# A change to a kernel

A Trainium2 kernel in raw Bass. Each change is traced through the code before it is run; then its result is given, and at the end why.

## The inputs

From the reference program:

~~~python
kernel_name = 'mk_gnn_resnorm_d1_gnn_r16_6e1e0a'
~~~

The reference program's inputs, by name, type and shape:

~~~text
x: float32 [3125, 128]
src: int32 [103125]
dst: int32 [103125]
L0_gnn_Wq1: float32 [128, 512]
L0_gnn_bq1: float32 [512]
L0_gnn_Wk1: float32 [128, 512]
L0_gnn_bk1: float32 [512]
L0_gnn_Wv1: float32 [128, 512]
L0_gnn_bv1: float32 [512]
L0_gnn_Ws1: float32 [128, 512]
L0_gnn_bs1: float32 [512]
L0_gnn_Wq2: float32 [512, 256]
L0_gnn_bq2: float32 [256]
L0_gnn_Wk2: float32 [512, 256]
L0_gnn_bk2: float32 [256]
L0_gnn_Wv2: float32 [512, 256]
L0_gnn_bv2: float32 [256]
L0_gnn_Ws2: float32 [512, 128]
L0_gnn_bs2: float32 [128]
~~~

## The kernel

This version passes the check below. Parts that the changes do not touch are left out, as marked.

~~~python
from contextlib import ExitStack
import concourse.bass as bass
import concourse.mybir as mybir
F32 = mybir.dt.float32
F16 = mybir.dt.float16
BF16 = mybir.dt.bfloat16
I32 = mybir.dt.int32
ALU = mybir.AluOpType
ACT = mybir.ActivationFunctionType
AX = mybir.AxisListType
RMAX = bass.bass_isa.ReduceOp.max
N = 3125
TP = 125
NT = N // TP
C = 128
H1, H2 = 4, 2
E = 103125
CE = 125
NCH = E // CE
CG = 11
CP = NCH // CG
PT = 4
PW = PT * TP
PIECES = [(a, min(a + PW, N)) for a in range(0, N, PW)]
NP = len(PIECES)
EXP_PARTS = ((0, 1), (2, 3), (4, 5, 6))
LEAD = 5
ROW_SPLIT = ((0, 112), (112, TP))
SA = 5
SB = N // SA
NB = 2
WR = NB * TP
WD = WR // SA
NW = -(-N // (2 * WD)) * 2
HB = -(-SB // 2)
KF = 15
KF0, KF1 = 9, 5
ROWS_BY_ACT = (4, 9, 11, 13)
RING = 5
PAD = -1.0
BIG = 2.0 ** 100
SCALE = float(C) ** -0.5
TINY = 1e-30
NO_EDGE = 1e28
P_UP = 2.0 ** 14
V_UP = 2.0 ** 12
EXPONENT = 0x7F800000
INVERSE = 254 << 23
EPS_DENOM = 1e-16
EPS_NORM = 1e-5
def blocks_of(k):
    return [v for v, has in enumerate((k < KF0, k >= KF1)) if has]
def wait(eng, sem, value):
    if not (isinstance(value, int) and value <= 0):
        eng.wait_ge(sem, value)
def tiles_of(p):
    return range(PIECES[p][0] // TP, PIECES[p][1] // TP)
def build(nc, x, src, dst, Wq1, bq1, Wk1, bk1, Wv1, bv1, Ws1, bs1,
          Wq2, bq2, Wk2, bk2, Wv2, bv2, Ws2, bs2, out):
    mask_dram = nc.dram_tensor("mask_scratch", (NW * WD, N), F32, kind="Internal").ap()
    hT_dram = nc.dram_tensor("hT_scratch", (NT, C, H1 * TP), F32, kind="Internal").ap()
    with ExitStack() as ctx:
        def sb(name, shape, dt=F32):
            return ctx.enter_context(nc.sbuf_tensor(name, shape, dt))
        ident = sb("ident", [C, C])
        h_max = sb("h_max", [C, H1, NT, 1])
        xres = sb("xres", [TP, NT, C])
        with ExitStack() as lay:
            def sb1(name, shape, dt=F32):
                return lay.enter_context(nc.sbuf_tensor(name, shape, dt))
            layer1 = {
                "featT": sb1("xT", [C, NT, 1, TP]),
                "KT": sb1("KT1", [C, H1, 2, N], F16),
                "V": sb1("V1", [TP, NT, H1, 2, C], F16),
                "v_back": sb1("v_back1", [C, H1 * C]),
                "Wq": sb1("Wq1_sb", [C, 1, H1 * C]),
                "Ws": sb1("Ws1_sb", [C, 1, H1 * C]),
                "bq": sb1("bq1_sb", [C, H1]),
                "bs": sb1("bs1_sb", [TP, H1 * C]),
            }
            mask_and_projections(nc, x, src, dst, Wk1, bk1, Wv1, bv1, Wq1, bq1, Ws1, bs1, bs2,
                                 ident, xres, layer1, mask_dram)
            attention(nc, 1, H1, 1, layer1, mask_dram, ident, hT_dram=hT_dram, h_max=h_max)
        with ExitStack() as lay:
            def sb2(name, shape, dt=F32):
                return lay.enter_context(nc.sbuf_tensor(name, shape, dt))
            layer2 = {
                "featT": sb2("hT", [C, NT, H1, TP]),
                "KT": sb2("KT2", [C, H2, 2, N], F16),
                "V": sb2("V2", [TP, NT, H2, 2, C], F16),
                "v_back": sb2("v_back2", [C, H2 * C]),
                "Wq": sb2("Wq2_sb", [C, H1, H2 * C]),
                "Ws": sb2("Ws2_sb", [C, H1, C]),
                "bq": sb2("bq2_sb", [C, H2]),
            }
            y = sb2("y", [TP, NT, C])
            stats = sb2("stats", [TP, NT, 6])
            projections2(nc, Wk2, bk2, Wv2, bv2, Wq2, bq2, Ws2, layer2, hT_dram, h_max, ident)
            attention(nc, 2, H2, H1, layer2, mask_dram, ident, xres=xres, y=y, stats=stats)
            layer_norm(nc, y, stats, out)
class Scales:
    def __init__(self, nc, sb, sem, layer, H, KC, W, v_row, bias_cols, v_back, abs_w, up, bank, ident):
        self.nc, self.H, self.KC, self.W = nc, H, KC, W
        self.v_row, self.cols = v_row, bias_cols
        self.v_back, self.abs_w, self.bank, self.ident = v_back, abs_w, bank, ident
        self.top = sb(f"feature_max{layer}", [C, KC])
        self.top_b = sb(f"feature_max_b{layer}", [C, KC, C])
        self.abs_rows = sb(f"bias_rows{layer}", [C, 3, H * C])
        self.up = up
        names = ("abs_weights", "feature_bounds", "bounds_summed", "ratio", "root", "scales", "scale_columns", "scaled")
        (self.s_abs, self.s_top, self.s_bound, self.s_ratio, self.s_root, self.s_up, self.s_colp, self.s_scaled) = (
            sem(f"{n}_ready{layer}") for n in names)
    def magnitudes(self, act):
        for i in range(3):
            act.activation(self.abs_w[:, i, :, :], self.W[i][:, :, :], ACT.Abs).then_inc(self.s_abs, 1)
            act.activation(self.abs_rows[:, i, :], self.v_row[:, :] if i == 2 else self.abs_rows[:, i, :], ACT.Abs).then_inc(self.s_abs, 1)
    def root(self, act):
        act.wait_ge(self.s_ratio, 1)
        act.activation(self.up[:, 0, :], self.up[:, 0, :], ACT.Sqrt).then_inc(self.s_root, 1)
    def bounds(self, pe):
        pe.wait_ge(self.s_abs, 6)
        pe.wait_ge(self.s_top, 1)
        for i in range(3):
            for k in range(self.KC):
                last = pe.matmul(self.bank[i][:, 0:self.H * C], self.top_b[:, k, :], self.abs_w[:, i, k, :],
                                 start=k == 0, stop=k == self.KC - 1)
            last.then_inc(self.s_bound, 1)
    def columns(self, pe):
        pe.wait_ge(self.s_up, 1)
        for i in range(2):
            for h in range(self.H):
                n = i * self.H + h
                last = pe.matmul(self.bank[4][:, n:n + 1], self.up[0:1, i, h * C:(h + 1) * C], self.ident[0:1, 0:1],
                                 start=True, stop=True)
        last.then_inc(self.s_colp, 1)
    def largest(self, dve, link, features):
        link(dve.tensor_reduce(self.top[:, :], features, AX.XY, ALU.max, apply_absolute_value=True))
        dve.tensor_copy(self.top_b[:, :, :], self.top[:, :].unsqueeze(2).broadcast_to([C, self.KC, C])
                        ).then_inc(self.s_top, 1)
    def scale(self, dve, link):
        up, bound, H = self.up, self.abs_rows, self.H
        def power(to, of):
            link(dve.tensor_scalar(to.bitcast(I32), of.bitcast(I32), EXPONENT, None, ALU.bitwise_and))
        def inverse(to, of, sem=None):
            link(dve.tensor_scalar(to.bitcast(I32), of.bitcast(I32), -1, INVERSE, ALU.mult, ALU.add), sem)
        for i in range(3):
            dve.wait_ge(self.s_bound, i + 1)
            ins = dve.scalar_tensor_tensor(bound[:, i, :], self.bank[i][:, 0:H * C], TINY, bound[:, i, :], ALU.max, ALU.add)
        link(ins)
        power(up[:, 0, :], bound[:, 0, :])
        inverse(up[:, 0, :], up[:, 0, :])
        dve.tensor_tensor(up[:, 0, :], bound[:, 1, :], up[:, 0, :], ALU.mult).then_inc(self.s_ratio, 1)
        power(self.v_back[:, :], bound[:, 2, :])
        inverse(up[:, 2, :], self.v_back[:, :])
        dve.tensor_scalar(self.v_back[:, :], self.v_back[:, :], 1.0 / (V_UP * P_UP), None, ALU.mult)
        link(dve.tensor_scalar(up[:, 2, :], up[:, 2, :], V_UP, None, ALU.mult))
        dve.wait_ge(self.s_root, 1)
        power(up[:, 0, :], up[:, 0, :])
        inverse(up[:, 1, :], up[:, 0, :], self.s_up)
        for i in (0, 2, 1):
            w = self.W[i]
            factor = up[:, i, :].unsqueeze(1).broadcast_to([C, self.KC, H * C])
            dve.tensor_tensor(w[:, :, :], w[:, :, :], factor, ALU.mult).then_inc(self.s_scaled, 1)
        dve.tensor_tensor(self.v_row[:, :], self.v_row[:, :], up[:, 2, :], ALU.mult).then_inc(self.s_scaled, 1)
        dve.wait_ge(self.s_colp, 1)
        for i in range(2):
            b = self.cols[i]
            dve.tensor_tensor(b[:, :], b[:, :], self.bank[4][:, i * H:(i + 1) * H], ALU.mult).then_inc(self.s_scaled, 1)
        self.wait_scaled(dve)
    def wait_weights(self, eng):
        eng.wait_ge(self.s_scaled, 2)
    def wait_scaled(self, eng):
        eng.wait_ge(self.s_scaled, 6)
def mask_and_projections(nc, x, src, dst, Wk, bk, Wv, bv, Wq, bq, Ws, bs, bs2,
                         ident, xres, L, mask_dram):
    xT, KT, V = L["featT"], L["KT"], L["V"]
    with ExitStack() as ctx:
        def sb(name, shape, dt=F32):
            return ctx.enter_context(nc.sbuf_tensor(name, shape, dt))
        def sem(name):
            return ctx.enter_context(nc.semaphore(name))
        Wk_sb, Wv_sb = sb("Wk1_sb", [C, 1, H1 * C]), sb("Wv1_sb", [C, 1, H1 * C])
        bk_sb, bv_sb = sb("bk1_sb", [C, H1]), sb("bv1_sb", [C, H1 * C])
        work = sb("work", [C, 5 * 512])
        abs_w = work[:, 0:3 * H1 * C].rearrange("c (i k n) -> c i k n", i=3, k=1)
        k_now = work[:, 3 * H1 * C:].rearrange("c (i n) -> c i n", i=2)
        v_now = sb("v_now", [TP, 2, H1, C])
        bs2_sb = sb("bs2_sb", [TP, C])
        ends_i = sb("ends_i", [CP, 2, CG * CE], I32)
        ends_f = ends_i[:, :, :].bitcast(F32)
        digit = sb("digit", [CE, NCH])
        at_least = v_now[:, :, :, :].rearrange("p i h c -> p (i h c)")[:, 0:NCH]
        row_of, col_of = sb("row_of", [CE, NCH + KF]), sb("col_of", [CE, NCH + KF])
        dstE, srcE = row_of[:, 0:NCH], col_of[:, 0:NCH]
        rows, cols = sb("rows", [CE, WR], F16), sb("cols", [CE, 2 * HB], F16)
        base = sb("base", [CE, NW])
        hot = sb("hot", [C, RING * (WR + 2 * HB)], BF16)
        row_hot = hot[0:CE, 0:RING * WR].rearrange("e (r n) -> e r n", r=RING)
        col_hot = hot[0:CE, RING * WR:].rearrange("e (r n) -> e r n", r=RING)
        up = hot[:, 0:2 * 3 * H1 * C].bitcast(F32).rearrange("c (i n) -> c i n", i=3)
        zeros = sb("zeros", [1, HB], BF16)
        tiny, big = sb("tiny", [TP, 1]), sb("big", [TP, 1])
        none, log = (work[0:TP, n * NB * 2 * HB:(n + 1) * NB * 2 * HB].rearrange("p (v b) -> p v b", v=NB) for n in range(2))
        win = sb("win", [CP, NW, CG])
        chunk_id = sb("chunk_id", [CP, CG])
        dmin, dmax = sb("dmin", [CP, CG]), sb("dmax", [CP, CG])
        below, touch = (sb(n, [CP, NW, CG]) for n in ("below", "touch"))
        span, span_all = sb("span", [CP, 4, NW]), sb("span_all", [CP, 4, NW])
        excess = sb("excess", [1, 3, NW])
        minus_rel, row_diff = sb("minus_rel", [CE, 2, KF]), sb("row_diff", [CE, 3, WR], BF16)
        one = sb("one", [CE, 1])
        first_c, steps_f, ends_cum, zero_row = (sb(n, [1, NW]) for n in ("first_c", "steps_f", "ends_cum", "zero_row"))
        end_c = sb("end_c", [1, NW])
        steps_i = sb("steps_i", [1, NW], I32)
        starts_f, offs_f = sb("starts_f", [1, NW]), sb("offs_f", [1, NW])
        table = sb("table", [1, 3, NW], I32)
        first_i = sb("first_i", [1, NW], I32)
        most, few = sb("most", [1, 1]), sb("few", [1, 1], I32)
        banks = ctx.enter_context(nc.psum_tensor("mask_banks", [C, 8, 512], F32))
        bank = [banks[:, i, :] for i in range(5)]
        def counts(u, v):
            i = 2 * NB * u + 2 * v
            return banks[0:TP, i:i + 2, 0:HB]
        s_ends = [sem("dst_loaded"), sem("src_loaded")]
        s_x, s_wk, s_bias, s_late = (sem(n) for n in ("x_loaded", "weights_loaded", "bias_loaded", "late_loaded"))
        s_ident0, s_ident, s_const = sem("ident_zeroed"), sem("ident_ready"), sem("const_ready")
        s_dve = sem("dve_chain")
        s_xtp, s_xt = sem("xT_in_psum"), sem("xT_ready")
        s_kp, s_k = sem("key_in_psum"), sem("key_ready")
        s_vp, s_v = sem("value_in_psum"), sem("value_ready")
        s_ep, s_e = sem("ends_in_psum"), sem("ends_ready")
        s_span, s_all = sem("span_ready"), sem("span_reduced")
        s_table = sem("table_ready")
        s_hot, s_hot_free = sem("hot_ready"), sem("hot_free")
        s_rel, s_diff, s_row_act = sem("relative_rows_ready"), sem("row_difference_ready"), sem("rows_by_act_ready")
        s_cnt = sem("count_in_psum")
        s_none, s_log, s_masked = sem("none_ready"), sem("logarithm_ready"), sem("mask_ready")
        s_stored = [sem("mask_stored_even"), sem("mask_stored_odd")]
# ... lines 239 to 243 left out
        def rows_cut(k):
            return slice(blocks_of(k)[0] * TP, (blocks_of(k)[-1] + 1) * TP)
        def ends_in(eng, which, dram):
            eng.dma_start(ends_i[:, which, :], dram.rearrange("(p n) -> p n", p=CP)).then_inc(s_ends[which], 16)
        XG = 4
        x_groups = [range(a, min(a + XG, NT)) for a in range(0, NT, XG)]
        EG = 6
        e_groups = [(w, g, min(g + EG, CG)) for w in range(2) for g in range(0, CG, EG)]
        KB, VB, EB = (0, 1), (2, 3), (0, 1)
        with nc.Block() as block:
# ... lines 254 to 268 left out
            def _(act):
# ... lines 270 to 301 left out
                def evacuate(w, u, step):
                    v = step // 2
                    if step == 0:
                        act.wait_ge(s_cnt, w + 1)
                    if step % 2 == 0:
                        wait(act, s_stored[v], 16 * len(ROW_SPLIT) * w)
                        act.activation(log[:, v, :].rearrange("p (a b) -> p a b", a=2), counts(u, v), ACT.Ln,
                                       bias=tiny[:, 0:1]).then_inc(s_log, 1)
                    else:
                        act.activation(none[:, v, :].rearrange("p (a b) -> p a b", a=2), counts(u, v), ACT.Relu,
                                       bias=big[:, 0:1], scale=-BIG).then_inc(s_none, 1)
                NA = len(ROWS_BY_ACT)
                def row_difference(w, u, n):
                    k = ROWS_BY_ACT[n]
                    if n == 0:
                        act.wait_ge(s_rel, w + 1)
                    wait(act, s_row_act, NA * (w + 1) + max(n - 2, 0))
                    act.activation(row_diff[:, n % 3, rows_cut(k)], rows[:, rows_cut(k)], ACT.Square,
                                   bias=minus_rel[:, u, k:k + 1]).then_inc(s_diff, 1)
                def make_rows(w, u, n):
                    k = ROWS_BY_ACT[n]
                    act.wait_ge(s_diff, NA * w + n + 1)
                    act.wait_ge(s_hot_free, KF * w + k + 1)
                    act.activation(row_hot[:, k % RING, rows_cut(k)], row_diff[:, n % 3, rows_cut(k)], ACT.Relu,
                                   bias=one[:, 0:1], scale=-1.0).then_inc(s_row_act, 1)
                def first_rows(w, u):
                    row_difference(w, u, 0)
                    row_difference(w, u, 1)
                    make_rows(w, u, 0)
                def other_rows(w, u, last=None):
                    for n in range(1, NA + 1):
                        if last is not None and n <= 2 * NB:
                            evacuate(last, 1 - u, n - 1)
                        if n + 1 < NA:
                            row_difference(w, u, n + 1)
                        if n < NA:
                            make_rows(w, u, n)
# ... lines 339 to 377 left out
                def link(ins):
                    steps[0] += 1
                    ins.then_inc(s_digit, 1)
                    pool.wait_ge(s_digit, steps[0])
# ... lines 382 to 405 left out
            def _(dve):
                chain = [0]
                def link(ins, sem=None):
                    chain[0] += sem is None
                    ins.then_inc(sem or s_dve, 1)
                    dve.wait_ge(sem or s_dve, chain[0] if sem is None else 1)
                dve.memset(zeros[:, :], 0.0).then_inc(s_hot_free, RING)
                dve.memset(row_of[:, NCH:NCH + KF], PAD).then_inc(s_row_act, len(ROWS_BY_ACT))
                dve.memset(col_of[:, NCH:NCH + KF], PAD)
                dve.memset(zero_row[:, :], 0.0).then_inc(s_none, 2 * NB)
# ... lines 416 to 486 left out
                def one_hot(u, row, col, w):
                    dve.tensor_scalar(row_hot[:, u, :], rows[:, :], row, base[:, bass.ds(w, 1)],
                                      ALU.subtract, ALU.is_equal)
                    dve.tensor_scalar(col_hot[:, u, :], cols[:, :], col, None, ALU.is_equal).then_inc(s_hot, 1)
                is_few = dve.value_load(few[0:1, 0:1], min_val=0, max_val=1)
                with dve.If(is_few > 0):
                    with dve.Fori(0, NW // 2) as i:
                        for u in range(2):
# ... lines 495 to 497 left out
                            row_w, col_w = row_of[:, bass.ds(c0, KF)], col_of[:, bass.ds(c0, KF)]
                            dve.wait_ge(s_row_act, len(ROWS_BY_ACT) * w)
                            dve.tensor_scalar(minus_rel[:, u, :], row_w, base[:, bass.ds(w, 1)], -1.0,
                                              ALU.add, ALU.mult).then_inc(s_rel, 1)
                            for k in range(KF):
                                dve.wait_ge(s_hot_free, KF * w + k + 1)
                                if k not in ROWS_BY_ACT:
                                    cut = rows_cut(k)
                                    dve.tensor_scalar(row_hot[:, k % RING, cut], rows[:, cut], row_w[:, k:k + 1],
# ... lines 507 to 521 left out
            def _(pe):
# ... lines 523 to 555 left out
                def product(u, hot, blocks, k=None):
                    for v in blocks:
                        for a in range(2):
                            ins = pe.matmul(counts(u, v)[:, a, :], row_hot[:, hot, v * TP:(v + 1) * TP],
                                            col_hot[:, hot, a * HB:(a + 1) * HB], start=k == (0, KF1)[v], stop=False,
                                            skip_group_check=True)
                    ins.then_inc(s_hot_free, 1)
                def add_zeros(u, width, first):
                    for v in range(NB):
                        for a in range(2):
                            ins = pe.matmul(counts(u, v)[:, a, 0:width], zeros[:, 0:TP], zeros[:, 0:width], start=first,
                                            stop=not first, skip_group_check=True)
                    return ins
                is_few = pe.value_load(few[0:1, 0:1], min_val=0, max_val=1)
                with pe.If(is_few > 0):
                    with pe.Fori(0, NW // 2) as i:
                        for u in range(2):
                            w = 2 * i + u
                            pe.wait_ge(s_none, NB * w + NB)
                            for k in range(KF):
                                pe.wait_ge(s_hot, KF * w + k + 1)
                                if k in ROWS_BY_ACT:
                                    pe.wait_ge(s_row_act, len(ROWS_BY_ACT) * (w + 1) + ROWS_BY_ACT.index(k) + 1)
                                product(u, k % RING, blocks_of(k), k)
                            add_zeros(u, 1, False).then_inc(s_cnt, 1)
# ... lines 581 to 593 left out
def projections2(nc, Wk, bk, Wv, bv, Wq, bq, Ws, L, hT_dram, h_max, ident):
    hT, KT, V = L["featT"], L["KT"], L["V"]
    with ExitStack() as ctx:
        def sb(name, shape, dt=F32):
            return ctx.enter_context(nc.sbuf_tensor(name, shape, dt))
        def sem(name):
            return ctx.enter_context(nc.semaphore(name))
# ... lines 601 to 605 left out
        bank = [ctx.enter_context(nc.psum_tensor(f"proj_bank{i}", [C, 512], F32)) for i in range(5)]
# ... lines 607 to 616 left out
            def _(sp):
                sp.dma_start(Wk_sb[:, :, :], Wk.rearrange("(k c) n -> c k n", c=C)).then_inc(s_w, 16)
                sp.dma_start(L["Wq"][:, :, :], Wq.rearrange("(k c) n -> c k n", c=C)).then_inc(s_w, 16)
                sp.dma_start(Wv_sb[:, :, :], Wv.rearrange("(k c) n -> c k n", c=C)).then_inc(s_w, 16)
                for i, b in enumerate((bk, bq)):
                    sp.dma_start(scales.abs_rows[:, i, :], b.partition_broadcast(C)).then_inc(s_rows, 16)
                sp.dma_start(bv_sb[:, :], bv.partition_broadcast(C)).then_inc(s_rows, 16)
                for p in range(NP):
                    t0, t1 = tiles_of(p)[0], tiles_of(p)[-1] + 1
                    sp.dma_start(hT[:, t0:t1, :, :].rearrange("c t h n -> c t (h n)"),
                                 hT_dram[t0:t1].rearrange("t c n -> c t n")).then_inc(s_h[p], 16)
# ... lines 628 to 646 left out
            def _(pool):
                for t in range(NT):
                    pool.wait_ge(s_v, t + 1)
                    pool.tensor_copy(V[:, t, :, 0, :], v_now[:, t % 2, :, :]).then_inc(s_vhi, 1)
# ... lines 651 to 653 left out
                def link(ins, sem=None):
                    chain[0] += sem is None
                    ins.then_inc(sem or s_dve, 1)
                    dve.wait_ge(sem or s_dve, chain[0] if sem is None else 1)
# ... lines 658 to 660 left out
                def value_low(t):
                    dve.wait_ge(s_vhi, t + 1)
                    dve.tensor_tensor(V[:, t, :, 1, :], v_now[:, t % 2, :, :], V[:, t, :, 0, :], ALU.subtract).then_inc(s_vlo, 1)
# ... lines 664 to 700 left out
def attention(nc, layer, H, KC, L, mask_dram, ident, hT_dram=None, h_max=None, xres=None, y=None, stats=None):
    featT, KT, V, v_back, Wq, Ws, bq = (L[n] for n in ("featT", "KT", "V", "v_back", "Wq", "Ws", "bq"))
    W = H * C if layer == 1 else C
    with ExitStack() as ctx:
        def sb(name, shape, dt=F32):
            return ctx.enter_context(nc.sbuf_tensor(f"{name}_l{layer}", shape, dt))
        def bank(name):
            return ctx.enter_context(nc.psum_tensor(f"{name}_l{layer}", [C, 512], F32))
        def sem(name):
            return ctx.enter_context(nc.semaphore(f"{name}_l{layer}"))
        q_now = sb("q_now", [C, 2, TP])
        QT = sb("QT", [C, 2, 2, TP], F16)
# ... lines 713 to 726 left out
        S = [bank(f"score{i}") for i in range(3)]
        T = [bank(f"transposed{i}") for i in range(2)]
# ... lines 729 to 742 left out
        EP = len(EXP_PARTS)
        def over_tiles(eng, body):
            body(0, 0, 0)
            with eng.Fori(0, (NT - 3) // 2) as i:
                body(2 * i + 1, i, 1)
                body(2 * i + 2, i + 1, 0)
            body(NT - 2, (NT - 2) // 2, 1)
            body(NT - 1, (NT - 1) // 2, 0)
        def is_first(t):
            return isinstance(t, int) and t == 0
        def exists(t):
            return not isinstance(t, int) or t < NT
        def ahead(t, h, n):
            return t + (h + n) // H, (h + n) % H
        def score_bank(h, p):
            return S[(p + h % 2) % 3]
        def score_bank_back(h, p):
            banks = [(q + g) % 3 for g in range(2) for q in range(NP)]
            n = h % 2 * NP + p
            return next(d for d in range(1, len(banks)) if banks[n - d] == banks[n])
        def flip_bank(h, p):
            return T[(h * NP + p) % 2]
# ... lines 765 to 767 left out
                def load_mask(t, parity):
                    for r0, r1 in ROW_SPLIT:
                        sp.dma_start(mask[r0:r1, parity, :], mask_dram[bass.ds(t * TP + r0, r1 - r0), :]
                                     ).then_inc(s_mask[parity], 16)
                def store_rowsT(t):
                    sp.wait_ge(s_r, t + 1)
                    sp.dma_start(hT_dram[bass.ds(t, 1)].rearrange("a p n -> (a p) n"), rowsT[:, :]).then_inc(s_stored, 16)
                def tile(t, i, parity):
                    if exists(t + 2):
                        sp.wait_ge(s_masked, NP * H * (t + 1))
                        load_mask(t + 2, parity)
                    if layer == 1:
                        store_rowsT(t)
# ... lines 781 to 787 left out
                def query_parts(n, u):
                    pool.wait_ge(s_qs, n + 1).then_inc(s_pool_seen, 1)
                    pool.tensor_copy(QT[:, u, 0, :], q_now[:, u, :]).then_inc(s_qh, 1)
                    pool.wait_ge(s_qh, n + 1)
                    pool.tensor_tensor(QT[:, u, 1, :], q_now[:, u, :], QT[:, u, 0, :], ALU.subtract).then_inc(s_q, 1)
# ... lines 793 to 824 left out
                def query(n, h):
                    act.wait_ge(s_qp, n + 1)
                    act.activation(q_now[:, h % 2, :], B_q[:, 0:TP], ACT.Identity, bias=bq_s[:, h:h + 1],
                                   scale=SCALE).then_inc(s_qs, 1)
                def rows_transposed(t):
                    act.wait_ge(s_rp, t + 1)
                    wait(act, s_stored, 16 * t)
                    wait(act, s_top, t)
                    act.activation(rowsT[:, :], B_skip[:, 0:H * TP], ACT.Relu).then_inc(s_r, 1)
                def exponentials(s, h, c):
                    if c == 0:
                        act.wait_ge(s_max, s + 1)
                    e = prob[:, h % 2, PIECES[EXP_PARTS[c][0]][0]:PIECES[EXP_PARTS[c][-1]][1]]
                    act.activation(e, e, ACT.Exp, bias=neg_max[:, h % 2:h % 2 + 1],
                                   accum_out=total[:, h % 2, c:c + 1]).then_inc(s_exp, 1)
                def high_part(s, h, p):
                    a, b = PIECES[p]
                    act.wait_ge(s_tp, NP * s + p + 1)
                    wait(act, s_pv, NP * (s - 1) + p + 1)
                    act.activation(probT[:, p, 0, 0:b - a], flip_bank(h, p)[0:TP, 0:b - a], ACT.Copy,
                                   scale=P_UP).then_inc(s_hi, 1)
# ... lines 846 to 889 left out
                def low_part(s, h, p):
                    a, b = PIECES[p]
                    dve.wait_ge(s_hi, NP * s + p + 1)
                    dve.scalar_tensor_tensor(probT[:, p, 1, 0:b - a], flip_bank(h, p)[0:TP, 0:b - a], P_UP,
                                             probT[:, p, 0, 0:b - a], ALU.mult, ALU.subtract).then_inc(s_t, 1)
# ... lines 895 to 910 left out
                def value_sum(s, h):
                    dve.wait_ge(s_pv, NP * (s + 1))
                    wait(dve, s_out, s - 1)
                    dve.tensor_copy(summed[:, h % 2, :], O[0:TP, C:2 * C]).then_inc(s_low, 1)
                    dve.wait_ge(s_low, s + 1)
                    dve.tensor_tensor(summed[:, h % 2, :], O[0:TP, 0:C], summed[:, h % 2, :], ALU.add).then_inc(s_sum, 1)
                def largest_features(t):
                    dve.wait_ge(s_r, t + 1)
                    dve.tensor_reduce(h_max[:, :, bass.ds(t, 1), 0], rowsT[:, :].rearrange("c (k n) -> c k n", k=H),
                                      AX.X, ALU.max).then_inc(s_top, 1)
# ... lines 921 to 961 left out
                def query(n, t, h):
                    wait(pe, s_qs, n)
                    for k in range(KC):
                        last = pe.matmul(B_q[:, 0:TP], Wq[:, k, h * C:(h + 1) * C],
                                         featT[:, bass.ds(t, 1), k, :].rearrange("c a n -> c (a n)"),
                                         start=k == 0, stop=k == KC - 1)
                    last.then_inc(s_qp, 1)
                def scores(s, h, p):
                    if p == 0:
                        pe.wait_ge(s_q, s + 1)
                    a, b = PIECES[p]
                    wait(pe, s_masked, NP * s + p + 1 - score_bank_back(h, p))
                    parts = ((0, 0), (0, 1), (1, 0))
                    for n, (i, j) in enumerate(parts):
                        last = pe.matmul(score_bank(h, p)[0:TP, 0:b - a], QT[:, h % 2, i, :], KT[:, h, j, a:b],
                                         start=n == 0, stop=n == len(parts) - 1)
                    last.then_inc(s_score, 1)
                def skip_product(t):
                    pe.wait_ge(s_feat, t + 1)
                    if layer == 1:
                        wait(pe, s_r, t)
                    else:
                        wait(pe, s_skip, t)
                    for k in range(KC):
                        last = pe.matmul(B_skip[0:TP, 0:W], feat_now[:, k, :], Ws[:, k, :], start=k == 0, stop=k == KC - 1)
                    last.then_inc(s_sp, 1)
                def rows_transposed(t):
                    pe.wait_ge(s_out, H * (t + 1))
                    for h in range(H):
                        last = pe.transpose(B_skip[:, h * TP:(h + 1) * TP], rows[:, h * C:(h + 1) * C], ident[0:TP, 0:TP])
                    last.then_inc(s_rp, 1)
                def transposes(s, p, h):
                    wait(pe, s_t, NP * s + p - 1)
                    c = next(c for c, pieces in enumerate(EXP_PARTS) if p in pieces)
                    pe.wait_ge(s_exp, EP * s + c + 1)
                    for i, t in enumerate(tiles_of(p)):
                        last = pe.transpose(flip_bank(h, p)[0:TP, i * TP:(i + 1) * TP], prob[:, h % 2, t * TP:(t + 1) * TP],
                                            ident[0:TP, 0:TP])
                    last.then_inc(s_tp, 1)
                def values(s, p, h):
                    pe.wait_ge(s_t, NP * s + p + 1)
                    if p == 0:
                        wait(pe, s_sum, s)
                    for i, t in enumerate(tiles_of(p)):
                        hi, lo = (probT[:, p, n, i * TP:(i + 1) * TP] for n in range(2))
                        pe.matmul(O[0:TP, 0:2 * C], hi, V[:, t, h, :, :].rearrange("p a c -> p (a c)"),
                                  start=t == 0, stop=False, skip_group_check=True)
                        last = pe.matmul(O[0:TP, 0:C], lo, V[:, t, h, 0, :], start=False, stop=t == NT - 1,
                                         skip_group_check=True)
                    last.then_inc(s_pv, 1)
# ... lines 1012 to 1043 left out
def layer_norm(nc, y, stats, out):
    with ExitStack() as ctx:
        moments = ctx.enter_context(nc.sbuf_tensor("moments", [TP, NT, 2], F32))
        dev = ctx.enter_context(nc.sbuf_tensor("dev", [TP, NT], F32))
        eps = ctx.enter_context(nc.sbuf_tensor("eps", [TP, 1], F32))
        s_eps, s_mom, s_dev, s_inv, s_y, s_outd = (ctx.enter_context(nc.semaphore(n)) for n in
# ... lines 1050 to 1052 left out
            def _(dve):
                dve.memset(eps[:, :], EPS_NORM).then_inc(s_eps, 1)
                for t in range(NT):
                    dve.bn_aggr(moments[:, t, :], stats[:, t, :]).then_inc(s_mom, 1)
                dve.wait_ge(s_dev, 1)
                dve.reciprocal(dev[:, :], dev[:, :]).then_inc(s_inv, 1)
                dve.wait_ge(s_inv, 1)
                for t in range(NT):
                    dve.tensor_scalar(y[:, t, :], y[:, t, :], moments[:, t, 0:1], dev[:, t:t + 1],
                                      ALU.subtract, ALU.mult).then_inc(s_y, 1)
            @block.scalar
            def _(act):
                act.wait_ge(s_eps, 1)
                act.wait_ge(s_mom, NT)
                act.activation(dev[:, :], moments[:, :, 1], ACT.Sqrt, bias=eps[:, 0:1]).then_inc(s_dev, 1)
            @block.sync
            def _(sp):
                sp.wait_ge(s_y, NT)
                sp.dma_start(out.rearrange("(t p) c -> p t c", p=TP), y[:, :, :]).then_inc(s_outd, 16)
                sp.wait_ge(s_outd, 16)
_INS = ["x", "src", "dst"] + ["L0_gnn_" + a + b + n for n in "12" for a, b in
                              (("W", "q"), ("b", "q"), ("W", "k"), ("b", "k"), ("W", "v"), ("b", "v"), ("W", "s"), ("b", "s"))]
def kernel(**inputs):
# ... lines 1076 to 1081 left out
    for name in _INS:
        a = _np.ascontiguousarray(inputs[name])
        arrays[f"in_{name}"] = a
        args.append(nc.dram_tensor(f"in_{name}", a.shape, _mybir.dt.from_np(a.dtype), kind="ExternalInput").ap())
    args.append(nc.dram_tensor("out", (N, C), F32, kind="ExternalOutput").ap())
# ... lines 1087 to 1090 left out
~~~

## The check

Each version is built for the chip and then run in the instruction-level simulator with its race detector on. The run must end, and the outputs must be finite and agree with the reference within bounds. A version can fail by a data race, a semaphore race, a deadlock, NaN or inf, wrong values, a read of memory that it has not written, or a refusal by the build. The simulator fills memory that was never written with NaN and refuses most reads of bytes that still belong to an earlier tile.

## Change 1, to the kernel above

~~~diff
--- before.py
+++ after.py
@@ -35,7 +35,7 @@
 HB = -(-SB // 2)
 KF = 15
 KF0, KF1 = 9, 5
-ROWS_BY_ACT = (4, 9, 11, 13)
+ROWS_BY_ACT = (4, 7, 11, 14)
 RING = 5
 PAD = -1.0
 BIG = 2.0 ** 100
~~~

### Trace

1. The diff has one hunk. `ROWS_BY_ACT` goes from (4, 9, 11, 13) to (4, 7, 11, 14). Its length stays 4, so `NA` and the DVE presets are unchanged. It decides which k of each window have `row_hot[:, k % RING, ...]` written by ACT through `row_diff` instead of by DVE. It touches `row_hot`, `row_diff`, `minus_rel`, and waits on `s_row_act`, `s_hot_free`, `s_diff`.

2. Shapes and cuts. With `KF0, KF1 = 9, 5`, `blocks_of(4)` = [0], `blocks_of(7)` = [0, 1], and 11 and 14 give [1]. So `rows_cut(7)` is 0:250, and the others are 0:125 or 125:250. `row_diff` is `[CE, 3, WR]` with WR = 250, so the wide cut fits. `minus_rel[:, u, 14:15]` is the last of KF = 15 columns and in bounds. `product` at k=7 reads rows 0:125 and 125:250, exactly what ACT writes.

3. Ownership. DVE skips a row under `if k not in ROWS_BY_ACT`, and PE adds its wait under `if k in ROWS_BY_ACT`; both read the same tuple. Thus 9 and 13 return to DVE, and 7 and 14 go to ACT. `ROWS_BY_ACT.index(k) + 1` is 1, 2, 3, 4 for 4, 7, 11, 14, and the tuple is ascending, so PE asks in the order ACT makes them.

4. `s_row_act` counts. The preset is 4. For w=0, PE waits for 5, 6, 7, 8; for w=1, 9 to 12; for the last window W, 4(W+1)+4. ACT adds four per window, one per `make_rows`. The values match.

5. Can ACT overwrite a ring slot still being read? `make_rows` waits `s_hot_free >= KF * w + k + 1`, with a preset of RING = 5. At w=0, k=7 this is 8, so three products (0, 1, 2) are done; slot 2 was last read by product 2. k=14 needs 15, so ten products (0 to 9) are done; slot 4 was last read by 9. At w=1, k=4 needs 20, fifteen products, including product 14 on slot 4. k=7 in slot 2 also writes block 1, last written by DVE at k=12 of the previous window; that product precedes the ones awaited. Closed by that wait.

6. The reverse: DVE now writes k=9 in slot 4 after ACT's k=4. DVE waits `s_hot_free` at 10 for w=0, five products, including product 4, before which PE waited for ACT's row. The same holds for k=12 after ACT's k=7 in slot 2: 13 means product 7 is done.

7. `row_diff` slots are n % 3: 0, 1, 2, 0. n=3 (k=14) waits `NA * (w + 1) + 1`, so `make_rows` n=0 of this window has finished reading slot 0. n=0 of the next window waits for all four rows of this one. Independent of k. `minus_rel` is rewritten after `s_row_act >= 4w`, which means all rows of window w-2 are made, so their differences were read.

8. Does ACT's order deadlock? `first_rows` makes k=4 after window w-1's last product, whose own ACT rows were all made earlier. In `other_rows`, n=1 evacuates step 0 (`s_cnt >= w`), then makes k=7 after product 2; n=2 makes k=11 after product 6; n=3 makes k=14 after product 9; n=4 evacuates step 3. PE needs `s_none >= 2w + 2`: for w=2 that is 6, the evacuation of window 0, done during window 1. Product 9 itself needs ACT's 4 and 7 only, both earlier on ACT. No cycle in these lines.

9. One ordering moved: evacuation step 3 of the previous window now follows product 9 of the current one instead of product 8. The consumer of `none` and `log` that raises `s_masked` stands in lines left out. Were DVE to wait for it before its k=9 operands, a cycle would arise; no printed line shows DVE doing so, and the matter is not decided here.

10. Values. ACT forms Square then Relu(1 - square), giving 1 at equality. A nonzero integer difference has square at least 1 after BF16 rounding, so it gives 0. PAD columns behind the last chunk are memset to -1.0. k=14 and k=7 differ from other k in no operand type, and `Square` and `Relu` were already in use.

11. Weighing. Ring slots, counts, cuts and deadlock checks close in the printed lines. The riskiest new access is ACT's two-block write at k=7 into slot 2, closed by `act.wait_ge(s_hot_free, KF * w + k + 1)`; the remaining doubt is the hidden mask consumer. The forecast is a pass.

Verdict before the run: it passes the check (chance of passing: 86 in 100).

### Result

The version passed the check.

## Why change 1 passed

A near version deadlocked:

~~~text
DeadlockException: Deadlock detected!
simulate(): machine quiescent with 8 timeline(s) still parked — deadlock:
  Core 0: PE waits for ACT, ACT waits for PE.
  The program has branches, so an instruction said to be still to come may never run.
  Core 0: PE is stuck at I-10881 (FusedRegOps, just before kernel.py:559): none_ready (Sem127) is 5 and must be >= 6. ACT I-359 (Activation, kernel.py:311) adds 1 on each pass of its loop, and ACT is stuck in that loop at I-400; 8 more instructions would add to it.
[cut]
~~~

From that version to this one:

~~~diff
--- before.py
+++ after.py
@@ -36,5 +36,5 @@
 KF = 15
 KF0, KF1 = 9, 5
-ROWS_BY_ACT = (3, 9, 12)
+ROWS_BY_ACT = (4, 7, 11, 14)
 RING = 5
 PAD = -1.0
~~~

The tuple's length matters as well as its entries. Code rule: `other_rows` runs `for n in range(1, NA + 1)` and evacuates step `n - 1` while `n <= 2 * NB`. All four steps of a window run only if `NA >= 2 * NB`, which is 4. Steps 1 and 3 each add one to `s_none`.

With (4, 7, 11, 14), `NA` is 4, so n=4 runs step 3 and every window adds two. From the preset 4, the count is 6 after window 0's evacuation, which meets PE's `pe.wait_ge(s_none, NB * w + NB)` at w=2.

The near version's (3, 9, 12) gives `NA` = 3. Only steps 0, 1 and 2 run, so window 0 adds one. The message shows this: `none_ready` "is 5 and must be >= 6", and "PE waits for ACT, ACT waits for PE". PE cannot start window 2. ACT's instruction I-400 is not named; likely it waits on something that only further PE products supply.

The entries hold too: each ACT write at k waits `act.wait_ge(s_hot_free, KF * w + k + 1)`, and PE and DVE take ownership from the same tuple. Behaviour on a chip was not run.

The trace in hindsight. Step 8 decided it: "n=4 evacuates step 3", with `s_none` reaching 6 for w=2, on the length of 4 set down in step 1. Recounting confirms this, and the ring counts of steps 5 and 6 and the slot reuse of step 7. Step 9's "One ordering moved" undercounts: evacuation step 1, which follows `make_rows` n=1, also moved, from after product 4 (k=9) to after product 2 (k=7), which only loosens it. Step 8 takes the order of `first_rows` and `other_rows` calls, and the `last` argument, from lines left out. Step 9 left the hidden mask consumer open; the passing run settles that it makes no cycle in the simulator. The trace did not spell out that `NA` below 4 would lose an evacuation.

To carry over. When a tuple of work items is edited and its length also bounds a loop that carries other work, check that the length still covers that work, here `NA >= 2 * NB`, before checking the entries' ring slots and semaphore counts.
